# A change to a kernel

A Trainium2 kernel in Tile. Each change is traced through the code before it is run; then its result is given, and at the end why.

## The inputs

From the reference program:

~~~python
kernel_name = 'mk_conv_attn_hybrid_d2_conv_nhwc256_ae8ea6'
~~~

The reference program's inputs, by name, type and shape:

~~~text
x: float32 [4, 32, 96, 256]
L0_conv_t_in_w: float32 [1024, 256]
L0_conv_t_conv_w: float32 [512, 4]
L0_conv_t_conv_b: float32 [512]
L0_conv_t_xproj_w: float32 [48, 512]
L0_conv_t_dt_w: float32 [512, 16]
L0_conv_t_dt_b: float32 [512]
L0_conv_t_A_log: float32 [512, 16]
L0_conv_t_D: float32 [512]
L0_conv_t_out_w: float32 [256, 512]
L0_conv_d_in_w: float32 [1024, 256]
L0_conv_d_conv_w: float32 [512, 4]
L0_conv_d_conv_b: float32 [512]
L0_conv_d_xproj_w: float32 [48, 512]
L0_conv_d_dt_w: float32 [512, 16]
L0_conv_d_dt_b: float32 [512]
L0_conv_d_A_log: float32 [512, 16]
L0_conv_d_D: float32 [512]
L0_conv_d_out_w: float32 [256, 512]
L1_attn_Wt: float32 [256, 32]
L1_attn_Wx: float32 [256, 32]
L1_attn_bh: float32 [32]
L1_attn_Wa: float32 [32, 1]
L1_attn_ba: float32 [1]
L1_ffn_W_gat: float32 [256, 16]
L1_ffn_att_src: float32 [4, 4]
L1_ffn_att_dst: float32 [4, 4]
L1_ffn_b_gat: float32 [16]
L1_ffn_ln_gamma: float32 [16]
L1_ffn_ln_beta: float32 [16]
L1_ffn_W1: float32 [4, 256, 512]
L1_ffn_b1: float32 [4, 512]
L1_ffn_W2: float32 [4, 512, 256]
L1_ffn_b2: float32 [4, 256]
L1_ffn_edge_index: int32 [2, 1048576]
~~~

## The kernel

This version passes the check below. Parts that the changes do not touch are left out, as marked.

~~~python
from contextlib import ExitStack
from itertools import chain
import concourse.bass as bass
import concourse.tile as tile
from concourse import bass_isa, mybir
from concourse._compat import with_exitstack
F32 = mybir.dt.float32
I32 = mybir.dt.int32
U16 = mybir.dt.uint16
BF16 = mybir.dt.bfloat16
AF = mybir.ActivationFunctionType
ALU = mybir.AluOpType
AX = mybir.AxisListType
PSUM = bass.MemoryType.PSUM
P = 128
B, NV, S, C = 4, 32, 96, 256
TOK = NV * S
M = B * TOK
NT = TOK // P
KC = C // P
DI, DS, DR, DCONV = 512, 16, 16, 4
EC = DI // P
GN_G = 32
T = 384
# ... lines 25 to 31 stand in the diff
NQT = P // QU
KQ = TOK // NQT
# ... lines 34 to 40 stand in the diff
HF = HEADS * NEXP
NE = 1048576
EW = NE // P
E1, G1 = 128, 16
EU, EG = 32, 2
NH = M // P
VALID = 1 << 14
ROW = HEADS + HF
class Layer0:
    def __init__(self, ctx, tc, ident, a, x1):
        self.nc = nc = tc.nc
# ... lines 52 to 63 stand in the diff
        nc, wk, ps, const = self.nc, self.wk, self.ps, self.const
        gavg = const.tile([P, P], F32, tag="gavg", name="gavg")
        nc.sync.dma_start(gavg, self.a["gavg"])
        eps = const.tile([P, 1], F32, tag="eps", name="eps")
        nc.vector.memset(eps, 1e-5)
        self.gm = const.tile([P, KC, B], F32, tag="gm", name="gm")
        self.gr = const.tile([P, KC, B], F32, tag="gr", name="gr")
        HB = TOK // 2
        NB = HB // 512
        for b in range(B):
            gm = self.gm[:, :, b]
            mv = wk.tile([P, KC, 2], F32, tag="gmv", name="gmv")
            gv = wk.tile([P, KC], F32, tag="gv", name="gv")
# ... lines 77 to 83 stand in the diff
                nc.vector.bn_aggr(mv[:, k, :], stats.rearrange("p i n s -> p (i n s)"))
            pg = ps.tile([P, T], F32, tag="pp", name="pg")
            nc.tensor.matmul(pg[:, :KC], gavg, mv[:, :, 0], start=True, stop=True)
            nc.vector.tensor_copy(gm, pg[:, :KC])
            nc.vector.tensor_tensor(gv, mv[:, :, 0], gm, ALU.subtract)
            nc.vector.tensor_tensor(gv, gv, gv, ALU.mult)
            nc.vector.tensor_tensor(gv, gv, mv[:, :, 1], ALU.add)
            pg2 = ps.tile([P, T], F32, tag="pp", name="pg2")
# ... lines 92 to 289 stand in the diff
        self.ident, self.x1, self.x2, self.xn2T = ident, x1, x2, xn2T
        self.tab_s, self.tab_a = tab_s, tab_a
        pool = lambda name, bufs, **k: ctx.enter_context(tc.tile_pool(name=name, bufs=bufs, **k))
        const = self.const = pool("atc", 1)
        self.rows, self.th, self.wk = pool("atr", 2), pool("atb", TH_BUFS), pool("atw", 1)
        self.ps_e = pool("ate", PE_BUFS, space=PSUM)
        self.ps_v = pool("atv", PV_BUFS, space=PSUM)
        def load(name, shape, ap):
            t = const.tile(shape, F32, tag=name, name=name)
            nc.sync.dma_start(t, ap)
            return t
        self.wt = load("wt_rep", [P, KC, P], a["wt_rep"].rearrange("(k p) m -> p k m", p=P))
        self.wx = load("wx_rep", [P, KC, P], a["wx_rep"].rearrange("(k p) m -> p k m", p=P))
        self.bh = load("bh_rep", [P, 1], a["bh_rep"])
# ... lines 304 to 310 left out
        self.sel = const.tile([P, QU], F32, tag="sel", name="sel")
        nc.vector.tensor_tensor(self.sel, ident[:, :QU], ident[:, QU:2 * QU], ALU.add)
        for q in range(2, P // QU):
            nc.vector.tensor_tensor(self.sel, self.sel, ident[:, q * QU:(q + 1) * QU], ALU.add)
        self.state = [{} for _ in range(B)]
# ... lines 316 to 322 stand in the diff
    def inverse_roots(self, mv):
        rs = self.rows.tile([P, NT], F32, tag="lrs", name="lrs")
        self.nc.scalar.activation(rs, mv[:, :, 1], AF.Sqrt, bias=self.eps)
        self.nc.vector.reciprocal(rs, rs)
        return rs
    def normalized(self, to, of, mv, rs, n):
        self.nc.vector.tensor_scalar(to, of, mv[:, n, 0:1], rs[:, n:n + 1], ALU.subtract, ALU.mult)
    def statistics(self, mv, n, row):
        st = self.wk.tile([P, 6], F32, tag="lst", name="lst", bufs=2)
        self.nc.vector.bn_stats(st, row)
        self.nc.vector.bn_aggr(mv[:, n, :], st)
    def transposed(self, rows):
        t = self.wk.tile([P, KC, CT * P], F32, tag="xTc", name="xTc")
        pt = self.psum("pt")
        for k in range(KC):
            for i in range(CT):
                c0 = (k * CT + i) * P
                self.nc.tensor.transpose(pt[:, c0:c0 + P], rows[:, i, k * P:(k + 1) * P], self.ident)
        self.nc.vector.tensor_copy(t.rearrange("p k x -> p (k x)"), pt)
        return t
    def keys(self, b):
# ... lines 344 to 420 stand in the diff
        t, u = n // NU, n % NU
        if u == 0:
            s["mx"] = self.wk.tile([P, NU], F32, tag="mx", name="mx", bufs=3)
            s["pvs"] = self.wk.tile([P, NU, C + 1], F32, tag="pvs", name="pvs")
        mx, pvs = s["mx"], s["pvs"]
        nb = self.wk.tile([P, 1], F32, tag="nb", name="nb", bufs=2)
        pes = pe[:, :, :KQ // 2]
        nc.vector.tensor_reduce(mx[:, u:u + 1], pes, AX.XY, ALU.max)
        nc.vector.tensor_tensor(mx[:, u:u + 1], mx[:, u:u + 1], self.ba, ALU.add)
        nc.vector.tensor_tensor(nb, self.ba, mx[:, u:u + 1], ALU.subtract)
        pr = self.wk.tile([P, KQ], F32, tag="pr", name="pr")
        nc.scalar.activation(pr.rearrange("p (j x) -> p j x", j=2), pes, AF.Exp, bias=nb,
                             accum_out=pvs[:, u, C:])
        NK = KQ // P
        pT = self.wk.tile([P, NK, P], F32, tag="pT", name="pT")
        def turn(i0, i1):
            pt = self.psum("ptw")
            for i in range(i0, i1):
                nc.tensor.transpose(pt[:, (i - i0) * P:(i - i0 + 1) * P], pr[:, i * P:(i + 1) * P],
                                    self.ident)
            nc.vector.tensor_copy(pT[:, i0:i1, :].rearrange("p i x -> p (i x)"),
                                  pt[:, :(i1 - i0) * P])
        def values():
            pv = self.psum("pv")
            for i in range(NK):
# ... lines 446 to 455 stand in the diff
        NU = P // QU
        f = self.wk.tile([P, NU], F32, tag="f", name="f", bufs=2)
        x = self.wk.tile([P, C], F32, tag="x", name="x", bufs=2)
        row0 = b * TOK + t * P
        src = self.x1[b].rearrange("v s c -> (v s) c")[t * P:(t + 1) * P, :]
        def factors():
# ... lines 462 to 470 left out
        def factors2():
# ... lines 472 to 476 left out
        def together():
            sf = self.wk.tile([P, NU, QU], F32, tag="sf", name="sf")
            po = self.psum("po")
            for u in range(NU):
# ... lines 481 to 503 stand in the diff
                    nc.tensor.matmul(ph[:, i * HF:(i + 1) * HF], xT[:, k, i * P:(i + 1) * P],
                                     self.wg[:, k, :], start=(k == 0), stop=(k == KC - 1))
            hb = self.wk.tile([P, CT, ROW], F32, tag="hb", name="hb")
            db = self.wk.tile([P, CT, HEADS], F32, tag="db", name="db")
            nc.vector.tensor_copy(hb[:, :, HEADS:],
                                  ph[:, :CT * HF].rearrange("p (n f) -> p n f", f=HF))
            tmp = self.wk.tile([P, CT, HF], F32, tag="gtmp", name="gtmp")
            for rep, dst in ((self.asr, hb), (self.adr, db)):
                nc.vector.tensor_tensor(tmp, hb[:, :, HEADS:],
                                        rep.unsqueeze(1).to_broadcast([P, CT, HF]), ALU.mult)
                nc.vector.tensor_reduce(dst[:, :, 0:HEADS],
                                        tmp.rearrange("p n (h x) -> p n h x", x=NEXP),
# ... lines 516 to 553 stand in the diff
    move = p.tile([P, EW], U16, tag="move", name="move")
    count = p.tile([P, 1], F32, tag="count", name="count")
    nc.vector.tensor_scalar(bit, keep, -1.0, 1.0, ALU.mult, ALU.add)
    nc.vector.tensor_tensor_scan(move, bit, bit, 0.0, ALU.add, ALU.max)
# ... lines 558 to 568 left out
def steps_of(nc, p, count, name):
    most = p.tile([P, 1], F32, tag=f"m_{name}", name=f"m_{name}")
    steps = p.tile([P, 1], I32, tag=f"s_{name}", name=f"s_{name}")
# ... lines 572 to 574 left out
def graph_gates(tc, a, tab_s, tab_a, tab_d, gates):
    nc = tc.nc
    with ExitStack() as ctx:
        const = ctx.enter_context(tc.tile_pool(name="gc", bufs=1))
        def load(name, n):
            t = const.tile([P, n], F32, tag=name, name=name)
            nc.sync.dma_start(t, a[name])
            return t
# ... lines 583 to 604 left out
        acc = const.tile([P, NH, ROW], F32, tag="acc", name="acc")
# ... lines 606 to 629 left out
        with ExitStack() as ectx:
# ... lines 631 to 634 left out
            with tc.tile_pool(name="ge", bufs=2) as p:
# ... lines 636 to 647 left out
            with tc.tile_pool(name="g1", bufs=3) as p, \
                    tc.tile_pool(name="g1p", bufs=1, space=PSUM) as ps:
# ... lines 650 to 711 left out
        with tc.tile_pool(name="gf", bufs=1) as p:
# ... lines 713 to 767 left out
def experts(tc, a, x2, xn2T, gates, out):
    nc = tc.nc
    FC = FF // P
    TB = 512
    NQ = TB // P
    with ExitStack() as ctx:
        const = ctx.enter_context(tc.tile_pool(name="fc", bufs=1))
        io = ctx.enter_context(tc.tile_pool(name="fi", bufs=2))
        hp = ctx.enter_context(tc.tile_pool(name="fh", bufs=2))
        ps_h = ctx.enter_context(tc.tile_pool(name="fp", bufs=4, space=PSUM))
        ps_o = ctx.enter_context(tc.tile_pool(name="fo", bufs=4, space=PSUM))
# ... lines 779 to 794 left out
                h = hp.tile([P, FC, TB], F32, tag="h1", name="h1")
# ... lines 796 to 802 left out
                    po = ps_o.tile([P, TB], F32, tag="po", name="po3")
# ... lines 804 to 815 left out
    dram = ctx.enter_context(tc.tile_pool(name="dram", bufs=1, space=bass.MemoryType.DRAM))
    x1 = [dram.tile([NV, S, C], F32, tag=f"x1_{b}", name=f"x1_{b}") for b in range(B)]
    x2 = dram.tile([M, C], F32, tag="x2", name="x2")
# ... lines 819 to 823 left out
    ident = keep.tile([P, P], F32, tag="ident", name="ident")
# ... lines 825 to 884 left out
~~~

## The check

Each version is built for the chip and then run in the instruction-level simulator with its race detector on. The run must end, and the outputs must be finite and agree with the reference within bounds. A version can fail by a data race, a semaphore race, a deadlock, NaN or inf, wrong values, a read of memory that it has not written, or a refusal by the build. The simulator fills memory that was never written with NaN and refuses most reads of bytes that still belong to an earlier tile. Tile gives a tile its slot at its first write; tiles of one tag take their slots in the order in which the code first writes them, while other ready work may be reordered; a deadlock over slots is found when the kernel is built.

## Change 1, to the kernel above

~~~diff
--- before.py
+++ after.py
@@ -25,7 +25,7 @@
 NF = DR + 2 * DS
 SG = 4
 SB = 2
-PP_BUFS, PY_BUFS, DA_BUFS = 1, 1, 3
+DA_BUFS = 3
 U_ATT = 32
 R_ATT = P // U_ATT
 QU = 32
@@ -34,7 +34,6 @@
 LAG = 2
 CT = 2
 TH_BUFS, PE_BUFS, PV_BUFS = 3, 1, 1
-SPREAD = 0.95
 JB = 512
 NJ = TOK // JB
 HEADS, NEXP, FF = 4, 4, 512
@@ -52,12 +51,12 @@
         self.ident, self.a, self.x1 = ident, a, x1
         pool = lambda name, bufs, **k: ctx.enter_context(tc.tile_pool(name=name, bufs=bufs, **k))
         self.const, self.wk, self.st = pool("l0c", 1), pool("l0w", 1), pool("l0s", 2)
-        self.ps, self.ps_y = pool("l0p", PP_BUFS, space=PSUM), pool("l0y", PY_BUFS, space=PSUM)
+        self.ps, self.ps_u = pool("l0p", 1, space=PSUM), pool("l0u", 1, space=PSUM)
         self.dram = pool("l0d", 1, space=bass.MemoryType.DRAM)
         ps_a = pool("l0a", 1, space=PSUM)
         self.dA = [ps_a.tile([P, 512], F32, tag=f"dA{i}", name=f"dA{i}") for i in range(DA_BUFS)]
         self.turn = 0
-        self.xt = [self.dram.tile([KC, P, NV, S], F32, tag="xt", name="xt", bufs=2)
+        self.xt = [self.dram.tile([KC, P, NV, S], F32, tag="xt", name="xt", bufs=3)
                    for _ in range(B)]
         self.group_norm()
     def group_norm(self):
@@ -77,7 +76,7 @@
             for k in range(KC):
                 stats = wk.tile([P, 2, NB, 6], F32, tag="gst", name="gst")
                 for i in range(2):
-                    xs = self.st.tile([P, HB], F32, tag="h", name="xs")
+                    xs = wk.tile([P, HB], F32, tag="dt", name="xs", bufs=2)
                     nc.sync.dma_start(xs, self.a["xT"][k * P:(k + 1) * P, b, i * HB:(i + 1) * HB])
                     for j in range(NB):
                         nc.vector.bn_stats(stats[:, i, j, :], xs[:, j * 512:(j + 1) * 512])
@@ -92,198 +91,373 @@
             nc.tensor.matmul(pg2[:, :KC], gavg, gv, start=True, stop=True)
             nc.scalar.activation(self.gr[:, :, b], pg2[:, :KC], AF.Sqrt, bias=eps)
         nc.vector.reciprocal(self.gr, self.gr)
-    def weights(self, w, name, keys, bufs=1):
-        nc, t = self.nc, {}
-        def load(key, shape, ap, bufs=bufs):
-            if key in keys:
-                t[key] = self.const.tile(shape, F32, tag=f"w_{key}", name=f"{name}_{key}", bufs=bufs)
-                nc.sync.dma_start(t[key], ap)
+    def weights(self, way, keys, bufs=1):
+        nc, t, w = self.nc, {}, self.a[way]
         w_in = w["in_wT"].rearrange("(k p) e -> p k e", p=P)
-        load("in_x", [P, KC, DI], w_in[:, :, :DI])
-        load("in_z", [P, KC, DI], w_in[:, :, DI:])
-        load("conv", [P, EC, DCONV], w["conv_w"].rearrange("(c p) k -> p c k", p=P))
-        load("convb", [P, EC], w["conv_b"])
-        load("xproj", [P, EC, NF], w["xproj_wT"].rearrange("(c p) f -> p c f", p=P))
-        load("dt", [DR, DI], w["dt_wT"])
-        load("dtb", [P, EC], w["dt_b"])
-        load("A", [P, EC, DS], w["A_log"].rearrange("(c p) s -> p c s", p=P))
-        load("D", [P, EC], w["D"])
-        load("out", [P, EC, C], w["out_wT"].rearrange("(c p) d -> p c d", p=P))
-        if "A" in keys:
-            nc.scalar.activation(t["A"], t["A"], AF.Exp)
-            nc.vector.tensor_scalar(t["A"], t["A"], -1.0, None, ALU.mult)
-        for key in ("xproj", "D", "out"):
-            if key in keys:
-                nc.vector.tensor_scalar(t[key], t[key], 0.5, None, ALU.mult)
-        if "xproj" in keys:
-            b = t["xproj"][:, :, DR:DR + DS]
-            nc.vector.tensor_scalar(b, b, 0.5, None, ALU.mult)
+        aps = {
+            "in_x": ([P, KC, DI], w_in[:, :, :DI]),
+            "in_z": ([P, KC, DI], w_in[:, :, DI:]),
+            "conv": ([P, EC, DCONV], w["conv_w"].rearrange("(c p) k -> p c k", p=P)),
+            "convb": ([P, EC], w["conv_b"]),
+            "xproj": ([P, EC, NF], w["xproj_wT"].rearrange("(c p) f -> p c f", p=P)),
+            "dt": ([DR, DI], w["dt_wT"]),
+            "dtb": ([P, EC], w["dt_b"]),
+            "A": ([P, EC, DS], w["A_log"].rearrange("(c p) s -> p c s", p=P)),
+            "D": ([P, EC], w["D"]),
+            "out": ([P, EC, C], w["out_wT"].rearrange("(c p) d -> p c d", p=P)),
+        }
+        for key in keys:
+            shape, ap = aps[key]
+            t[key] = self.const.tile(shape, F32, tag=f"w_{key}", name=f"{way}_{key}", bufs=bufs)
+            nc.sync.dma_start(t[key], ap)
         return t
-    def front(self, b, way, i, blk):
+    def scale_front(self, t):
+        nc, x = self.nc, t["xproj"]
+        nc.vector.tensor_scalar(x, x, 0.5, None, ALU.mult)
+        nc.vector.tensor_scalar(x[:, :, DR:DR + DS], x[:, :, DR:DR + DS], 0.5, None, ALU.mult)
+    def scale_states(self, t):
+        nc = self.nc
+        nc.scalar.activation(t["A"], t["A"], AF.Exp)
+        nc.vector.tensor_scalar(t["A"], t["A"], -1.0, None, ALU.mult)
+        nc.vector.tensor_scalar(t["D"], t["D"], 0.5, None, ALU.mult)
+    def front(self, blk):
         nc, wk, ps = self.nc, self.wk, self.ps
-        L, ns = (S, T // NV) if way == "t" else (NV, T // NV)
-        blk.update(b=b, way=way, i=i, L=L)
-        if i == 0:
-            self.wf = self.weights(self.a[way], way, ("in_x", "conv", "convb", "xproj", "dt", "dtb"))
-        w = self.wf
-        xin = wk.tile([P, KC, T], F32, tag="xin", name="xin", bufs=2)
+        b, way, i, L = blk["b"], blk["way"], blk["i"], blk["L"]
+        ns = T // NV
+        jobs = {}
+        def at(slot):
+            return lambda f: jobs.setdefault(slot, []).append(f)
+        v = {}
+        @at(0 if way == "t" else 9)
+        def _():
+            v["xin"] = xin = wk.tile([P, KC, T], F32, tag="xin", name="xin", bufs=2)
+            for k in range(KC):
+                if way == "t":
+                    nc.sync.dma_start(xin[:, k, :],
+                                      self.a["xT"][k * P:(k + 1) * P, b, i * T:(i + 1) * T])
+                else:
+                    nc.sync.dma_start(xin[:, k, :].rearrange("p (v s) -> p v s", s=ns),
+                                      self.xt[b][k, :, :, i * ns:(i + 1) * ns])
+            if way == "t":
+                blk["x"] = lambda k: xin[:, k, :]
+            else:
+                blk["x"] = lambda k: xin[:, k, :].rearrange("p (v s) -> p s v", s=ns)
+            blk["xc"] = [None] * EC
         if way == "t":
-            for k in range(KC):
-                nc.sync.dma_start(xin[:, k, :],
-                                  self.a["xT"][k * P:(k + 1) * P, b, i * T:(i + 1) * T])
-                nc.vector.tensor_scalar(xin[:, k, :], xin[:, k, :], self.gm[:, k, b:b + 1],
-                                        self.gr[:, k, b:b + 1], ALU.subtract, ALU.mult)
-            x = blk["x"] = lambda k: xin[:, k, :]
-        else:
-            for k in range(KC):
-                nc.sync.dma_start(xin[:, k, :].rearrange("p (v s) -> p v s", s=ns),
-                                  self.xt[b][k, :, :, i * ns:(i + 1) * ns])
-            x = blk["x"] = lambda k: xin[:, k, :].rearrange("p (v s) -> p s v", s=ns)
-        yield
-        dt = wk.tile([P, EC, T], F32, tag="dt", name="dt", bufs=2)
-        blk["dt"], blk["xc"] = dt, []
-        for e in range(EC):
-            px = ps.tile([P, T], F32, tag="pp", name="px")
-            for k in range(KC):
-                nc.tensor.matmul(px, w["in_x"][:, k, e * P:(e + 1) * P], x(k),
-                                 start=(k == 0), stop=(k == KC - 1))
-            acc = wk.tile([P, T], F32, tag="acc", name="acc", bufs=2)
-            nc.vector.tensor_scalar(acc, px, w["conv"][:, e, DCONV - 1:DCONV],
-                                    w["convb"][:, e:e + 1], ALU.mult, ALU.add)
-            a3 = acc.rearrange("p (q l) -> p q l", l=L)
-            p3 = px.rearrange("p (q l) -> p q l", l=L)
-            for j in range(1, DCONV):
+            @at(8)
+            def _():
+                for k in range(KC):
+                    nc.vector.tensor_scalar(v["xin"][:, k, :], v["xin"][:, k, :],
+                                            self.gm[:, k, b:b + 1], self.gr[:, k, b:b + 1],
+                                            ALU.subtract, ALU.mult)
+        def conv(e, s_mm, s_c0, s_c1, s_th, s_out):
+            @at(s_mm)
+            def _():
+                v["px"] = ps.tile([P, T], F32, tag="pp", name="px")
+                for k in range(KC):
+                    nc.tensor.matmul(v["px"], self.wf["in_x"][:, k, e * P:(e + 1) * P],
+                                     blk["x"](k), start=(k == 0), stop=(k == KC - 1))
+            def tap(j):
+                a3 = v["acc"].rearrange("p (q l) -> p q l", l=L)
+                p3 = v["px"].rearrange("p (q l) -> p q l", l=L)
                 nc.vector.scalar_tensor_tensor(
-                    a3[:, :, j:], p3[:, :, :L - j], w["conv"][:, e, DCONV - 1 - j:DCONV - j],
+                    a3[:, :, j:], p3[:, :, :L - j], self.wf["conv"][:, e, DCONV - 1 - j:DCONV - j],
                     a3[:, :, j:], ALU.mult, ALU.add)
-            yield
-            xc = wk.tile([P, T], F32, tag="xc", name="xc", bufs=2 * EC - 1)
-            nc.scalar.activation(xc, acc, AF.Tanh, scale=0.5)
-            nc.vector.scalar_tensor_tensor(xc, xc, 1.0, acc, ALU.add, ALU.mult)
-            blk["xc"].append(xc)
-            yield
-        pd = ps.tile([P, T], F32, tag="pp", name="pd")
-        for e in range(EC):
-            nc.tensor.matmul(pd[:NF, :], w["xproj"][:, e, :], blk["xc"][e],
-                             start=(e == 0), stop=(e == EC - 1))
-        dbl = wk.tile([NF, T], F32, tag="dbl", name="dbl", bufs=1)
-        nc.vector.tensor_copy(dbl, pd[:NF, :])
-        blk["bc"] = self.dram.tile([2 * DS, T], F32, tag="bc", name="bc", bufs=3)
-        nc.sync.dma_start(blk["bc"], dbl[DR:, :])
-        yield
-        for e in range(EC):
-            pt = ps.tile([P, T], F32, tag="pp", name="pt")
-            nc.tensor.matmul(pt, w["dt"][:, e * P:(e + 1) * P], dbl[:DR, :], start=True, stop=True)
-            nc.vector.tensor_scalar(dt[:, e, :], pt, w["dtb"][:, e:e + 1], None, ALU.add)
-            yield
-        ua = self.st.tile([P, EC, T], F32, tag="h", name="ua")
-        ub = self.st.tile([P, EC, T], F32, tag="h", name="ub")
-        nc.vector.scalar_tensor_tensor(ua, dt, -1.0, dt, ALU.mult, ALU.min)
-        nc.scalar.activation(ua, ua, AF.Exp)
-        nc.gpsimd.tensor_scalar(ub, ua, 1.0, None, ALU.add)
-        nc.vector.scalar_tensor_tensor(ua, ub, 1.0, ua, ALU.subtract, ALU.subtract)
-        nc.scalar.activation(ub, ub, AF.Ln)
-        nc.gpsimd.tensor_tensor(ub, ub, ua, ALU.subtract)
-        nc.vector.scalar_tensor_tensor(dt, dt, 0.0, ub, ALU.max, ALU.add)
-        yield
-    def back(self, blk, step):
+            @at(s_c0)
+            def _():
+                v["acc"] = wk.tile([P, T], F32, tag="acc", name="acc", bufs=2)
+                nc.vector.tensor_scalar(v["acc"], v["px"], self.wf["conv"][:, e, DCONV - 1:DCONV],
+                                        self.wf["convb"][:, e:e + 1], ALU.mult, ALU.add)
+                tap(1)
+            @at(s_c1)
+            def _():
+                tap(2)
+                tap(3)
+                v["acc", e] = v["acc"]
+            @at(s_th)
+            def _():
+                xc = blk["xc"][e] = wk.tile([P, T], F32, tag="xc", name="xc", bufs=EC + 1)
+                nc.scalar.activation(xc, v["acc", e], AF.Tanh, scale=0.5)
+            @at(s_out)
+            def _():
+                xc = blk["xc"][e]
+                nc.vector.scalar_tensor_tensor(xc, xc, 1.0, v["acc", e], ALU.add, ALU.mult)
+        conv(0, 13, 14, 15, 16, 18)
+        conv(1, 19, 20, 21, 22, 24)
+        conv(2, 22, 23, 24, 25, 27)
+        conv(3, 25, 26, 27, 29, 30)
+        @at(31)
+        def _():
+            v["pd"] = ps.tile([P, T], F32, tag="pp", name="pd")
+            for e in range(EC):
+                nc.tensor.matmul(v["pd"][:NF, :], self.wf["xproj"][:, e, :], blk["xc"][e],
+                                 start=(e == 0), stop=(e == EC - 1))
+        @at(32)
+        def _():
+            v["dbl"] = wk.tile([NF, T], F32, tag="acc", name="dbl", bufs=2)
+            nc.vector.tensor_copy(v["dbl"], v["pd"][:NF, :])
+            blk["bc"] = self.dram.tile([2 * DS, T], F32, tag="bc", name="bc", bufs=3)
+            nc.sync.dma_start(blk["bc"], v["dbl"][DR:, :])
+            blk["dt"] = wk.tile([P, EC, T], F32, tag="dt", name="dt", bufs=2)
+            v["ua"] = wk.tile([P, EC, T], F32, tag="ua", name="ua")
+            v["ub"] = wk.tile([P, EC, T], F32, tag="ub", name="ub")
+        def step(e, s_mm, s_out):
+            @at(s_mm)
+            def _():
+                v["pt"] = ps.tile([P, T], F32, tag="pp", name="pt")
+                nc.tensor.matmul(v["pt"], self.wf["dt"][:, e * P:(e + 1) * P], v["dbl"][:DR, :],
+                                 start=True, stop=True)
+            @at(s_out)
+            def _():
+                bias = self.wf["dtb"][:, e:e + 1]
+                nc.vector.tensor_scalar(blk["dt"][:, e, :], v["pt"], bias, None, ALU.add)
+        step(0, 33, 33)
+        step(1, 34, 35)
+        step(2, 36, 36)
+        step(3, 37, 37)
+        @at(38)
+        def _():
+            nc.gpsimd.tensor_scalar(v["ua"], blk["dt"], 0.0, 2.0, ALU.max, ALU.mult)
+            nc.gpsimd.tensor_tensor(v["ua"], blk["dt"], v["ua"], ALU.subtract)
+        @at(40)
+        def _():
+            nc.scalar.activation(v["ua"], v["ua"], AF.Exp)
+        @at(41)
+        def _():
+            nc.gpsimd.tensor_scalar(v["ub"], v["ua"], 1.0, None, ALU.add)
+        @at(42)
+        def _():
+            nc.vector.scalar_tensor_tensor(v["ua"], v["ub"], 1.0, v["ua"], ALU.subtract,
+                                           ALU.subtract)
+        @at(44)
+        def _():
+            nc.scalar.activation(v["ub"], v["ub"], AF.Ln)
+        @at(45)
+        def _():
+            nc.gpsimd.tensor_tensor(v["ub"], v["ub"], v["ua"], ALU.subtract)
+        @at(47)
+        def _():
+            nc.vector.scalar_tensor_tensor(blk["dt"], blk["dt"], 0.0, v["ub"], ALU.max, ALU.add)
+        return jobs
+    def broadcast(self, blk, name, i):
+        t = self.st.tile([P, SB, T], F32, tag=name, name=name)
+        o = i * SB % DS + (DS if name == "bC" else 0)
+        self.nc.sync.dma_start(
+            t, blk["bc"][o:o + SB, :].unsqueeze(0).to_broadcast([P, SB, T]))
+        blk.setdefault(name, {})[i] = t
+    def back(self, blk, then):
         nc, wk, st, ps = self.nc, self.wk, self.st, self.ps
         L = blk["L"]
-        if blk["i"] == 0:
-            for t in self.dA:
-                nc.vector.memset(t[:, :T].rearrange("p (q l) -> p q l", l=L)[:, :, 0:1], 0.0)
-            self.wb = self.weights(self.a[blk["way"]], blk["way"], ("in_z", "A", "D", "out"))
-        w, x, dt = self.wb, blk["x"], blk["dt"]
-        out = blk["out"] = []
+        jobs, later = {}, {}
+        NG = DS // SG
+        HALF = SG // SB
+        y = blk["y"] = [None] * EC
+        z = {}
+        def put(slot, f):
+            where, slot = (jobs, slot) if slot < 48 else (later, slot - 48)
+            where.setdefault(slot, []).append(f)
+        def fetch(name, j):
+            n = EC * NG * HALF
+            if j < n or then:
+                self.broadcast(blk if j < n else then, name, j % n)
         def inner(t):
             return t.rearrange("p (q l) -> p q l", l=L)[:, :, 1:]
+        def decays(e, i):
+            def f():
+                for s in range(2):
+                    dA = self.dA[self.turn % DA_BUFS]
+                    self.turn += 1
+                    z["dA", e, i + s] = dA
+                    nc.scalar.activation(inner(dA[:, :T]), inner(blk["dt"][:, e, :]), AF.Exp,
+                                         scale=blk["w"]["A"][:, e, i + s:i + s + 1])
+            return f
+        def inputs(e, j):
+            def f():
+                dB = z["dB"] = st.tile([P, SB, T], F32, tag="dB", name="dB", bufs=1)
+                nc.vector.tensor_tensor(dB, blk["bB"].pop(j),
+                                        z["dtu"].unsqueeze(1).to_broadcast([P, SB, T]), ALU.mult)
+                fetch("bB", j + 2)
+            return f
+        def scans(e, i, j):
+            def f():
+                h = z["h", j] = st.tile([P, SB, T], F32, tag="h", name="h", bufs=3)
+                for s in range(SB):
+                    nc.vector.tensor_tensor_scan(h[:, s, :], z.pop(("dA", e, i + s))[:, :T],
+                                                 z["dB"][:, s, :], 0.0, ALU.mult, ALU.add)
+            return f
+        def outputs(j):
+            def f():
+                h = z["h", j]
+                nc.gpsimd.tensor_tensor(h, h, blk["bC"].pop(j), ALU.mult)
+                fetch("bC", j + 2)
+            return f
+        def sums(e, j):
+            def f():
+                h0, h1 = z.pop(("h", j)), z.pop(("h", j + 1))
+                nc.gpsimd.tensor_tensor(h0, h0, h1, ALU.add)
+                nc.gpsimd.tensor_tensor(h0[:, 0, :], h0[:, 0, :], h0[:, 1, :], ALU.add)
+                nc.gpsimd.tensor_tensor(y[e], y[e], h0[:, 0, :], ALU.add)
+            return f
+        def begin(e):
+            def f():
+                z["dtu"] = self.ps_u.tile([P, T], F32, tag="dtu", name="dtu")
+                nc.vector.tensor_tensor(z["dtu"], blk["dt"][:, e, :], blk["xc"][e], ALU.mult)
+            return f
+        def skip(e):
+            def f():
+                y[e] = wk.tile([P, T], F32, tag="y", name="y", bufs=EC + 1)
+                nc.gpsimd.tensor_scalar(y[e], blk["xc"][e], blk["w"]["D"][:, e:e + 1], None,
+                                        ALU.mult)
+            return f
+        def gate(e):
+            def f():
+                nc.gpsimd.tensor_tensor(y[e], y[e], z["zs", e], ALU.mult)
+            return f
+        def gate_product(e):
+            def f():
+                z["pz"] = ps.tile([P, T], F32, tag="pp", name="pz")
+                for k in range(KC):
+                    nc.tensor.matmul(z["pz"], blk["w"]["in_z"][:, k, e * P:(e + 1) * P],
+                                     blk["x"](k), start=(k == 0), stop=(k == KC - 1))
+            return f
+        def gate_tanh(e):
+            def f():
+                z["zs", e] = wk.tile([P, T], F32, tag="zs", name="zs")
+                nc.scalar.activation(z["zs", e], z["pz"], AF.Tanh, scale=0.5)
+            return f
+        def gate_out(e):
+            def f():
+                nc.vector.scalar_tensor_tensor(z["zs", e], z["zs", e], 1.0, z["pz"], ALU.add,
+                                               ALU.mult)
+            return f
         for e in range(EC):
-            py = self.ps_y.tile([P, T], F32, tag="py", name="py")
-            dtu = wk.tile([P, T], F32, tag="dtu", name="dtu", bufs=2)
-            nc.gpsimd.tensor_tensor(dtu, dt[:, e, :], blk["xc"][e], ALU.mult)
-            for g in range(DS // SG):
-                h = st.tile([P, SG, T], F32, tag="h", name="h")
-                for s0 in range(0, SG, SB):
-                    i0 = g * SG + s0
-                    bB = st.tile([P, SB, T], F32, tag="bB", name="bB")
-                    bC = st.tile([P, SB, T], F32, tag="bC", name="bC")
-                    for t, o in ((bB, 0), (bC, DS)):
-                        row = blk["bc"][o + i0:o + i0 + SB, :]
-                        nc.sync.dma_start(t, row.unsqueeze(0).to_broadcast([P, SB, T]))
-                    dB = st.tile([P, SB, T], F32, tag="dB", name="dB", bufs=1)
-                    nc.vector.tensor_tensor(dB, bB, dtu.unsqueeze(1).to_broadcast([P, SB, T]),
-                                            ALU.mult)
-                    for s in range(SB):
-                        dA = self.dA[self.turn % DA_BUFS]
-                        self.turn += 1
-                        nc.scalar.activation(inner(dA[:, :T]), inner(dt[:, e, :]), AF.Exp,
-                                             scale=w["A"][:, e, i0 + s:i0 + s + 1])
-                        nc.vector.tensor_tensor_scan(h[:, s0 + s, :], dA[:, :T], dB[:, s, :], 0.0,
-                                                     ALU.mult, ALU.add)
-                    hs = h[:, s0:s0 + SB, :]
-                    nc.gpsimd.tensor_tensor(hs, hs, bC, ALU.mult)
-                n = SG // 2
-                while n:
-                    nc.gpsimd.tensor_tensor(h[:, :n, :], h[:, :n, :], h[:, n:2 * n, :], ALU.add)
-                    n //= 2
-                nc.tensor.matmul(py, self.ident, h[:, 0, :], start=(g == 0),
-                                 stop=(g == DS // SG - 1))
-                step()
-                yield
-            pz = ps.tile([P, T], F32, tag="pp", name="pz")
-            for k in range(KC):
-                nc.tensor.matmul(pz, w["in_z"][:, k, e * P:(e + 1) * P], x(k),
-                                 start=(k == 0), stop=(k == KC - 1))
-            zs = wk.tile([P, T], F32, tag="zs", name="zs", bufs=2)
-            nc.scalar.activation(zs, pz, AF.Tanh, scale=0.5)
-            nc.vector.scalar_tensor_tensor(zs, zs, 1.0, pz, ALU.add, ALU.mult)
-            yv = wk.tile([P, T], F32, tag="yv", name="yv", bufs=EC)
-            nc.vector.scalar_tensor_tensor(yv, blk["xc"][e], w["D"][:, e:e + 1], py,
-                                           ALU.mult, ALU.add)
-            nc.gpsimd.tensor_tensor(yv, yv, zs, ALU.mult)
-            out.append(yv)
+            for g in range(NG):
+                m = e * NG + g
+                s, j, i = 3 * m, HALF * m, g * SG
+                if g == 0:
+                    put(s, begin(e))
+                put(s, inputs(e, j))
+                put(s, decays(e, i))
+                put(s + 1, scans(e, i, j))
+                put(s + 1, inputs(e, j + 1))
+                put(s + 1, decays(e, i + SB))
+                put(s + 2, scans(e, i + SB, j + 1))
+                put(s + 2, outputs(j))
+                put(s + 3, outputs(j + 1))
+                put(s + 3, sums(e, j))
+            put(12 * e + 1, skip(e))
+            put(12 * e + 4, gate_product(e))
+            put(12 * e + 5, gate_tanh(e))
+            put(12 * e + 6, gate_out(e))
+            put(12 * e + 12, gate(e))
+        return jobs, later
     def end(self, blk):
-        nc, wk, ps, w = self.nc, self.wk, self.ps, self.wb
-        b, i, yv = blk["b"], blk["i"], blk["out"]
+        nc, wk, ps = self.nc, self.wk, self.ps
+        b, i, y = blk["b"], blk["i"], blk["y"]
         ns, nv, nq = T // NV, T // S, P // NV
-        if blk["way"] == "t":
-            for k in range(KC):
-                po = ps.tile([P, T], F32, tag="pp", name="po")
-                for e in range(EC):
-                    nc.tensor.matmul(po, w["out"][:, e, k * P:(k + 1) * P], yv[e],
-                                     start=(e == 0), stop=(e == EC - 1))
-                xo = wk.tile([P, T], F32, tag="xo", name="xo", bufs=1)
-                nc.vector.tensor_copy(xo, po)
-                nc.sync.dma_start(self.xt[b][k, :, i * nv:(i + 1) * nv, :],
-                                  xo.rearrange("p (v s) -> p v s", s=S))
-            return
-        for q in range(T // P):
-            s0 = i * ns + q * nq
-            xr = wk.tile([P, C], F32, tag="xr", name="xr", bufs=2)
-            nc.sync.dma_start(xr, self.a["x"][b, :, s0:s0 + nq, :].rearrange("v s c -> s v c"))
-            po = ps.tile([P, T], F32, tag="pp", name="po2")
-            for e in range(EC):
-                nc.tensor.matmul(po[:, :C], yv[e][:, q * P:(q + 1) * P], w["out"][:, e, :],
-                                 start=(e == 0), stop=(e == EC - 1))
-            nc.vector.tensor_tensor(xr, xr, po[:, :C], ALU.add)
-            nc.sync.dma_start(self.x1[b][:, s0:s0 + nq, :].rearrange("v s c -> s v c"), xr)
+        jobs, v = {}, {}
+        def first(k):
+            def f():
+                po = v["po"] = ps.tile([P, T], F32, tag="pp", name="po")
+                w = blk["wo"]["out"]
+                if blk["way"] == "t":
+                    for e in range(EC):
+                        nc.tensor.matmul(po, w[:, e, k * P:(k + 1) * P], y[e],
+                                         start=(e == 0), stop=(e == EC - 1))
+                else:
+                    s0 = i * ns + k * nq
+                    v["xr"] = wk.tile([P, C], F32, tag="xo", name="xr")
+                    nc.sync.dma_start(v["xr"],
+                                      self.a["x"][b, :, s0:s0 + nq, :].rearrange("v s c -> s v c"))
+                    for e in range(EC):
+                        nc.tensor.matmul(po[:, :C], y[e][:, k * P:(k + 1) * P], w[:, e, :],
+                                         start=(e == 0), stop=(e == EC - 1))
+            return f
+        def second(k):
+            def f():
+                if blk["way"] == "t":
+                    xo = wk.tile([P, T], F32, tag="xo", name="xo")
+                    nc.vector.tensor_copy(xo, v["po"])
+                    nc.sync.dma_start(self.xt[b][k, :, i * nv:(i + 1) * nv, :],
+                                      xo.rearrange("p (v s) -> p v s", s=S))
+                else:
+                    s0 = i * ns + k * nq
+                    nc.vector.tensor_tensor(v["xr"], v["xr"], v["po"][:, :C], ALU.add)
+                    nc.sync.dma_start(self.x1[b][:, s0:s0 + nq, :].rearrange("v s c -> s v c"),
+                                      v["xr"])
+            return f
+        for k, (s0, s1) in zip(range(KC if blk["way"] == "t" else T // P),
+                               ((2, 3), (7, 8), (9, 11))):
+            jobs[s0], jobs[s1] = [first(k)], [second(k)]
+        return jobs
     def run(self):
-        order = [(b, way, i) for b in range(B) for way in "td" for i in range(TOK // T)]
-        ahead = None
-        for n, key in enumerate(order):
-            if ahead is None:
-                blk = {}
-                ahead = self.front(*key, blk)
-            for _ in ahead:
-                yield key[0], False, 3.0
-            now, ahead = blk, None
-            if n + 1 < len(order) and (key[1], order[n + 1][1]) != ("t", "d"):
-                blk = {}
-                ahead = self.front(*order[n + 1], blk)
-            for _ in self.back(now, lambda: next(ahead, None) if ahead is not None else None):
-                yield key[0], False, 10.0
-            self.end(now)
-            yield key[0], key[1:] == ("d", TOK // T - 1), 3.0
+        order, NBLK = [], TOK // T
+        for b in range(B):
+            order += [(b, "t", i) for i in range(1 if b else 0, NBLK)]
+            if b + 1 < B:
+                order.append((b + 1, "t", 0))
+            order += [(b, "d", i) for i in range(NBLK)]
+        blocks = [{"b": b, "way": w, "i": i, "L": S if w == "t" else NV} for b, w, i in order]
+        FRONT, STATES = ("in_x", "conv", "convb", "xproj", "dt", "dtb"), ("A", "D", "in_z")
+        def states_weights(blk):
+            blk["w"] = {**self.weights(blk["way"], ("A", "D"), 2), **self.weights(blk["way"], ("in_z",))}
+            self.scale_states(blk["w"])
+        first = blocks[0]
+        self.wf = self.weights(first["way"], FRONT)
+        self.scale_front(self.wf)
+        states_weights(first)
+        def alone(*parts):
+            for slot in range(48):
+                fs = [f for part in parts for f in part.get(slot, [])]
+                for f in fs:
+                    f()
+                if fs:
+                    yield None
+        yield from alone(self.front(first))
+        left, ending = {}, {}
+        for n, blk in enumerate(blocks):
+            then = blocks[n + 1] if n + 1 < len(blocks) else None
+            old = blocks[n - 1] if n else None
+            fresh = then and n + 2 < len(blocks) and blocks[n + 2]["way"] != then["way"]
+            if old is None or old["way"] != blk["way"]:
+                for t in self.dA:
+                    self.nc.vector.memset(
+                        t[:, :T].rearrange("p (q l) -> p q l", l=blk["L"])[:, :, 0:1], 0.0)
+            for j in range(2):
+                for name in ("bB", "bC"):
+                    if not left:
+                        self.broadcast(blk, name, j)
+            breaks = then and (then["way"], then["i"]) == ("d", 0) and then["b"] == blk["b"]
+            jobs, later = self.back(blk, None if breaks else then)
+            ahead = self.front(then) if then and not breaks else {}
+            for slot in range(48):
+                fs = left.get(slot, []) + jobs.get(slot, []) + ending.get(slot, []) + ahead.get(slot, [])
+                for f in fs:
+                    f()
+                if slot == 12:
+                    if old is None or old["way"] != blk["way"]:
+                        blk["wo"] = self.weights(blk["way"], ("out",))
+                        w = blk["wo"]["out"]
+                        self.nc.vector.tensor_scalar(w, w, 0.5, None, ALU.mult)
+                    else:
+                        blk["wo"] = old["wo"]
+                if slot == 42 and then:
+                    if then["way"] == blk["way"]:
+                        then["w"] = blk["w"]
+                    else:
+                        states_weights(then)
+                    if fresh:
+                        self.wf = self.weights(blocks[n + 2]["way"], FRONT)
+                        self.scale_front(self.wf)
+                yield (old["b"] if old and slot == 11 and (old["way"], old["i"]) == ("d", NBLK - 1)
+                       else None)
+            left, ending = later, self.end(blk)
+            if breaks:
+                yield from alone(left, ending)
+                left, ending = {}, {}
+                yield from alone(self.front(then))
+        yield from alone(left, ending)
+        yield blocks[-1]["b"]
 class Attention:
     def __init__(self, ctx, tc, ident, a, x1, x2, xn2T, tab_s, tab_a):
         self.nc = nc = tc.nc
@@ -316,7 +490,7 @@
     def psum(self, name):
         return self.ps_v.tile([P, JB], F32, tag="pv", name=name)
     def tiles_of(self, x, j):
-        t = self.wk.tile([P, CT, C], F32, tag="x4", name="x4")
+        t = self.wk.tile([P, CT, C], F32, tag="x4", name="x4", bufs=2)
         self.nc.sync.dma_start(
             t, x[j * CT * P:(j + 1) * CT * P, :].rearrange("(n p) c -> p n c", p=P))
         return t
@@ -344,77 +518,104 @@
         nc, s = self.nc, self.state[b]
         x1 = self.x1[b].rearrange("v s c -> (v s) c")
         mv = s["mv"] = self.rows.tile([P, NT, 2], F32, tag="mv1", name="mv1")
-        for j in range(NT // CT):
-            x = self.tiles_of(x1, j)
+        N = NT // CT
+        x = self.tiles_of(x1, 0)
+        for j in range(N):
+            ahead = self.tiles_of(x1, (j + 1) % N)
             for i in range(CT):
                 self.statistics(mv, j * CT + i, x[:, i, :])
-            yield 1.0
+            x = ahead
+            yield
         rs = s["rs"] = self.inverse_roots(mv)
-        krep = s["krep"] = self.rows.tile([P, TOK], F32, tag="krep", name="krep")
-        qsel = s["qsel"] = self.rows.tile([P, TOK // R_ATT], F32, tag="qsel", name="qsel")
+        krep = self.rows.tile([P, TOK], F32, tag="krep", name="krep")
+        qsel = self.rows.tile([P, TOK // R_ATT], F32, tag="qsel", name="qsel")
         W = CT * P
-        for j in range(NT // CT):
-            x = self.tiles_of(x1, j)
+        for j in range(N):
+            ahead = self.tiles_of(x1, j + 1) if j + 1 < N else None
             for i in range(CT):
                 self.normalized(x[:, i, :], x[:, i, :], mv, rs, j * CT + i)
+            yield
             xT = self.transposed(x)
-            yield 2.0
+            x = ahead
+            yield
             pq = self.psum("pq")
-            for k in range(KC):
-                nc.tensor.matmul(pq[:, :W], self.wt[:, k, :], xT[:, k, :], start=(k == 0),
-                                 stop=(k == KC - 1))
+            for c0, w in ((0, self.wt), (W, self.wx)):
+                for k in range(KC):
+                    nc.tensor.matmul(pq[:, c0:c0 + W], w[:, k, :], xT[:, k, :], start=(k == 0),
+                                     stop=(k == KC - 1))
             for r in range(R_ATT):
                 rp = slice(r * U_ATT, (r + 1) * U_ATT)
                 nc.vector.tensor_copy(
                     qsel[rp, j * W // R_ATT:(j + 1) * W // R_ATT],
                     pq[rp, :W].rearrange("p (g r) -> p g r", r=R_ATT)[:, :, r])
-            yield 2.0
-            pk = self.psum("pk")
-            for k in range(KC):
-                nc.tensor.matmul(pk[:, :W], self.wx[:, k, :], xT[:, k, :], start=(k == 0),
-                                 stop=(k == KC - 1))
-            nc.vector.tensor_scalar(krep[:, j * W:(j + 1) * W], pk[:, :W], self.bh, None, ALU.add)
-            yield 2.0
-    def values_of(self, b):
+            nc.vector.tensor_scalar(krep[:, j * W:(j + 1) * W], pq[:, W:2 * W], self.bh, None,
+                                    ALU.add)
+            if j == N - 1:
+                s["krep"], s["qsel"] = krep, qsel
+            yield
+    def load_values(self, b):
         s = self.state[b]
         xn = s["xn"] = self.rows.tile([P, NT, C], F32, tag="xn", name="xn", bufs=1)
         src = self.x1[b].rearrange("v s c -> (v s) c").rearrange("(n p) c -> p n c", p=P)
         for q in range(NJ):
             self.nc.sync.dma_start(xn[:, q * 4:(q + 1) * 4, :], src[:, q * 4:(q + 1) * 4, :])
-        for n in range(NT):
-            self.normalized(xn[:, n, :], xn[:, n, :], s["mv"], s["rs"], n)
         s["mv2"] = self.rows.tile([P, NT, 2], F32, tag="mv2", name="mv2")
-    def units(self, b):
-        nc, s = self.nc, self.state[b]
+    def normalize_values(self, b, q):
+        s = self.state[b]
+        for n in range(q * NT // 6, (q + 1) * NT // 6):
+            self.normalized(s["xn"][:, n, :], s["xn"][:, n, :], s["mv"], s["rs"], n)
+    def units(self, side):
+        nc = self.nc
         todo, behind = [], []
         NK = QU // R_ATT
+        PER = TOK // R_ATT
         def scores(pe, k, th):
             for j in range(2):
                 for q in range(NQT):
                     c0 = q * KQ + j * KQ // 2
                     nc.tensor.matmul(pe[q * QU:(q + 1) * QU, j, :KQ // 2], self.wa[:, k, :],
                                      th[:, c0:c0 + KQ // 2], start=(k == 0), stop=(k == NK - 1))
-        for i in range(TOK // R_ATT + LAG):
-            if i < TOK // R_ATT:
+        def beside():
+            while side:
+                try:
+                    return next(side[0])
+                except StopIteration:
+                    side.pop(0)
+        i = 0
+        while i < B * PER + LAG or todo:
+            b, col = divmod(i, PER)
+            if b < B and "krep" not in self.state[b]:
+                yield "wait"
+                beside()
+                continue
+            if b < B:
+                s = self.state[b]
                 th = self.th.tile([P, TOK], F32, tag="th", name="th")
-                nc.scalar.activation(th, s["krep"], AF.Tanh, bias=s["qsel"][:, i:i + 1])
+                nc.scalar.activation(th, s["krep"], AF.Tanh, bias=s["qsel"][:, col:col + 1])
                 behind.append(th)
-            if i == LAG:
-                self.values_of(b)
-            if i >= LAG:
+            yield b
+            busy = None
+            if behind and i >= LAG:
                 n, k = divmod(i - LAG, NK)
                 if k == 0:
                     pe = self.ps_e.tile([P, 2, JB], F32, tag="pe", name="pe")
                 scores(pe, k, behind.pop(0))
                 if k == NK - 1:
                     assert not todo
-                    todo = self.unit_tail(b, n, pe)
-                elif todo:
-                    todo.pop(0)()
-            yield
-        for f in todo:
-            f()
-            yield
+                    todo = self.unit_tail(*divmod(n, TOK // QU), pe)
+                    busy = True
+            if todo and busy is None:
+                busy = todo.pop(0)()
+            if b < B and col == LAG + 3:
+                self.load_values(b)
+            if b < B and LAG + 4 <= col < LAG + 10:
+                self.normalize_values(b, col - LAG - 4)
+            if b and col == LAG + 10:
+                side.append(self.after(b - 1))
+            if busy is None:
+                beside()
+            i += 1
+        side.append(self.after(B - 1))
     def unit_tail(self, b, n, pe):
         nc, s = self.nc, self.state[b]
         NU = P // QU
@@ -446,10 +647,14 @@
                 for q in range(NQT):
                     nc.tensor.matmul(pv[q * QU:(q + 1) * QU, :C], pT[:, i, q * QU:(q + 1) * QU],
                                      s["xn"][:, q * NK + i, :], start=(i == 0), stop=(i == NK - 1))
-            nc.vector.tensor_copy(pvs[:, u, :C], pv[:, :C])
-        steps = [lambda: turn(0, 4), lambda: turn(4, NK), values]
+            s["pv"] = pv
+            return "pv"
+        def kept():
+            nc.vector.tensor_copy(pvs[:, u, :C], s["pv"][:, :C])
+        steps = [lambda: turn(0, 4), lambda: turn(4, NK), values, kept]
         if u == NU - 1:
-            steps += self.tile_tail(b, t, mx, pvs)
+            first, *rest = self.tile_tail(b, t, mx, pvs)
+            steps = steps[:3] + [lambda: (kept(), first())[1]] + rest
         return steps
     def tile_tail(self, b, t, mx, pvs):
         nc, s = self.nc, self.state[b]
@@ -481,23 +686,33 @@
                 nc.vector.tensor_scalar(sf[:, u, :], self.sel, f[:, u:u + 1], None, ALU.mult)
                 nc.tensor.matmul(po[u * QU:(u + 1) * QU, :C + 1], sf[:, u, :], pvs[:, u, :],
                                  start=True, stop=True)
+            s["po"] = po
+            return "po"
+        def outputs():
+            po = s["po"]
             sm = self.wk.tile([P, 1], F32, tag="sm", name="sm", bufs=2)
             nc.vector.reciprocal(sm, po[:, C:C + 1])
             nc.vector.scalar_tensor_tensor(x, po[:, :C], sm, x, ALU.mult, ALU.add)
             self.statistics(s["mv2"], t, x)
             nc.sync.dma_start(self.x2[row0:row0 + P, :], x)
-        return [factors, factors2, together]
+        return [factors, factors2, together, outputs]
     def after(self, b):
         nc, mv = self.nc, self.state[b]["mv2"]
+        N = NT // CT
+        x2 = self.x2[b * TOK:(b + 1) * TOK, :]
+        x = self.tiles_of(x2, 0)
         rs = self.inverse_roots(mv)
-        for j in range(NT // CT):
+        yield
+        for j in range(N):
             rowsd = slice(b * TOK + j * CT * P, b * TOK + (j + 1) * CT * P)
-            x = self.tiles_of(self.x2[b * TOK:(b + 1) * TOK, :], j)
+            ahead = self.tiles_of(x2, j + 1) if j + 1 < N else None
             for i in range(CT):
                 self.normalized(x[:, i, :], x[:, i, :], mv, rs, j * CT + i)
+            yield
             xT = self.transposed(x)
             nc.sync.dma_start(self.xn2T[:, :, rowsd].rearrange("k p m -> p k m"), xT)
-            yield 2.0
+            x = ahead
+            yield
             ph = self.psum("ph")
             for i in range(CT):
                 for k in range(KC):
@@ -516,38 +731,25 @@
                                         AX.X, ALU.add)
             nc.sync.dma_start(self.tab_s[rowsd, :].rearrange("(n p) f -> p n f", p=P), hb)
             nc.sync.dma_start(self.tab_a[rowsd, :].rearrange("(n p) f -> p n f", p=P), db)
-            yield 2.0
+            yield
 def layers(tc, ident, a, x1, x2, xn2T, tab_s, tab_a):
+    E = mybir.EngineType
     with ExitStack() as ctx:
         l0 = Layer0(ctx, tc, ident, a, x1)
         att = Attention(ctx, tc, ident, a, x1, x2, xn2T, tab_s, tab_a)
-        flow = l0.run()
-        def first_layer(b):
-            for _, done, worth in flow:
-                yield worth
-                if done:
-                    return
-        for part in (first_layer(0), att.keys(0)):
-            for _ in part:
-                pass
-        STEPS = TOK // R_ATT
-        for b in range(B):
-            beside, worth = [], 0.0
-            if b > 0:
-                beside.append(att.after(b - 1))
-                worth += 4.0 * NT / CT
-            if b + 1 < B:
-                beside += [first_layer(b + 1), att.keys(b + 1)]
-                worth += TOK // T * 2 * (4 * EC * 10.0 + 3.0) + 14 * 3.0 + 7.0 * NT / CT
-            beside, due = chain(*beside), 0.0
-            for _ in att.units(b):
-                due += worth / (SPREAD * STEPS)
-                while due > 0:
-                    due -= next(beside, worth)
-            for _ in beside:
-                pass
-        for _ in att.after(B - 1):
-            pass
+        flow, side = l0.run(), []
+        with tc.manual_schedule(engines={E.PE, E.Activation, E.DVE, E.Pool}):
+            def slot():
+                done = next(flow, None)
+                if done is not None:
+                    side.append(att.keys(done))
+            while not side:
+                slot()
+            for now in att.units(side):
+                slot()
+            for part in side:
+                for _ in part:
+                    pass
 def packed_edges(nc, p, keep, values):
     go = p.tile([P, EW], U16, tag="go", name="go")
     bit = p.tile([P, EW], U16, tag="bit", name="bit")
~~~

### Trace

1. Hunks in order.
 - Constants: `PP_BUFS`, `PY_BUFS` and `SPREAD` go; `DA_BUFS` stays 3.
 - Layer0 pools: `py` goes and a one-bank pool `l0u` (tag `dtu`) comes; DRAM `xt` goes to 3 bufs. Group-norm `xs` moves to tag `dt`.
 - `weights`, `front`, `back`, `end`, `run`: rewritten, with `front`, `back` and `end` as dictionaries of slots 0..47. Tags include `xin`, `acc` (now also `dbl`), `xc`, `dt`, `ua`, `ub`, `y`, `zs`, `xo`, `bB`, `bC`, `dB`, `h`, `pp`.
 - Attention: `x4` gets 2 bufs, `pq` holds two products, `values` and `together` are split from their PSUM reads, and `units` spans all b.
 - `layers`: manual order on PE, Activation, DVE and Pool.

2. PSUM space. `dA` takes 3 banks, `pp` 1, `dtu` 1, `pe` ([P, 2, 512] fp32) 2 and `pv` 1. That is 8 of 8.

3. With a fixed order, a tile written before its slot's last reader can be a deadlock, as when that reader stands behind the write on the same engine. Does one-buffer `pp` ever overlap? `pz` lives in slots 4-6, 16-18, 28-30, 40-42. `po` lives in 2-3, 7-8, 9-11. `px` lives in 13-15, 19-21, 22-24, 25-27. `pd` is 31-32, and `pt` is 33, 34-35, 36, 37. No two intervals share a slot, so each writer follows the prior reader.

4. `acc`, 2 bufs: e0 14-18, e1 20-24, e2 23-27, e3 26-30, `dbl` 32-37. At most two are alive. `v["px"]` and `v["acc"]` are replaced only after `tap(3)`; for e1 that is slot 21 against 22 and 23.

5. `xc`, 5 bufs. The current block last reads `xc[e]` in `skip(e)` at 12e+1: 1, 13, 25, 37. The next block writes at 16, 22, 25, 29. At 25 the order `jobs.get(slot, []) + ending...+ ahead` puts `skip(2)` first. At 29 exactly five are alive: old `xc[3]` and four new.

6. `y`, 5 bufs: written at 1, 13, 25, 37; the old four are read by `first(k)` at 2, 7, 9. At slot 1 five are alive, and by 13 the old ones are free. `gate(3)` lands on slot 48, hence `left` slot 0, after its `sums`, before `end` reads at slot 2. `zs` lives 12e+5 to 12e+12, and the next write is at 12e+17.

7. Scan chain for m=0: slot 0 `begin`, `inputs`, `decays` (banks 0, 1); slot 1 `scans` read 0 and 1 before `decays` writes 2 and 0; slot 2 reads 2 and 0; slot 3 writes 1 and 2. For m=15, `scans` ends at 47, and only `outputs(31)`, `sums` and `gate` spill. `dB` with one buffer is rewritten after its scans, since `put(s + 1, scans...)` precedes `inputs`. `h` has at most two or three alive in three slots. `dtu` is last read at 12e+10 and rewritten at 12e+12.

8. Are the first columns of `dA` zero when L changes? The memset runs at the start of a block whose way differs from the old one; no spilled job touches `dA`, and `inner` never writes those columns. This closes.

9. `bB`/`bC`: `fetch` counts to n = 4*4*2 = 32. `inputs(30)` at 45 fetches index 0 of `then`, whose `bc` was written at 32. `outputs(31)` in `left` slot 0 fetches `bC` 1, popped at slot 3. Offset `i * SB % DS` gives 0, 2..14, matching `g*SG`. At the break (3,t,7) nothing is prefetched, `left` is emptied, and the next block's `if not left` loads both.

10. Weights. `wf` for a changed way loads at slot 42, after the last front use at 37. For n=7, `then`=(1,t,0) and blocks[9]=(0,d,0), so d weights arrive before block 8 runs that front. At the break they were loaded one block earlier. `in_z` is last read at 40. `A` is still read at 46, and its 2 bufs cover that. `out` loads at slot 12, after `end`'s last use at 9. The halvings of xproj, its B part, D and out are all kept.

11. `xt`: front of (b,d,0) reads at slot 9 of block (b+1,t,0); `end` of (b,t,7) stores at 3 and 8 of that block. For b=3, `alone(left, ending)` precedes the front. xt[3] is first written in block (2,d,0), long after xt[0] was read.

12. Operands. Pool now handles `ua`, `y`, `h` and `zs`, all SBUF; the Trainium skill's PSUM page bars GpSimd from PSUM, and `dtu` and `pz` are touched only by other engines. DVE ops take at most one PSUM tensor (`dtu`, `dA`, `px` or `pz`). `dt - 2*max(dt,0)` equals -|dt|, the old `min(-dt, dt)`.

13. Attention `pv`, one buffer. `values` returns "pv", so `busy` blocks `beside()` until `kept`; "po" does likewise. Could the "wait" branch slip in between? It can start only at i=768b. There i-1-LAG = 765 mod 768, so k=5, and the pending tail is u=2 with four steps, spent at k=3. `todo` is empty, so nothing is open.

14. The last unit has 3+1+3 = 7 steps in k=0..6, so `assert not todo` holds. `pvs`, one buffer, is last read in `together` at k=5 and replaced at k=7. `xn`, one buffer: old `values` at col 4, load at col 5, normalize at 6..11, first new `values` at col 12.

15. `lrs`, 2 bufs, shared by `keys` and `after`: K_b is read to col 11 of b; `after(b-1)` joins at col 12. K0, K1, A0, K2 never need three alive. `krep` and `mv1` alternate safely, as keys(b+2) begins a whole item later.

16. Both products of `pq` share a bank. The first group stops before the second's start flag; the PSUM page says that clears bits and not data. `x4` holds only current and ahead, with no interleaving since `side` runs one generator at a time. For items 0 to 2 `keys(done)` is made at slot 11, after the last `x1` store in that slot; for item 3 it is made at the final yield, after `alone(left, ending)`. `after(B-1)` is appended once, since the loop ends at i=3081, before col 12.

17. SBUF, bytes per partition.
 - Layer0 work was 49664+27648 = 77312 and is now 52224+24576 = 76800. A and D add about 288 and `x4` adds 2048, net about +1.8 KB.
 - Visible total: Layer0 work 76800 plus group-norm scraps 224 and constants 16416 = 93440; `th` 36864; rows 56256; attention work about 19650; its constants about 3550; ident 512. That makes about 210270 against about 212,800 usable.
 - The remaining `keep` tiles are in left-out lines, so the total cannot be finished. The visible part fits.

18. Weighing. No certain fault appears: every one-buffer tile closes in issue order, and the new schedule is topological in program order. The riskiest access is `pq` written into `pv` beside an unread `pv`; `if busy is None: beside()` closes it, along with the empty `todo` at i=768b. Residual risk is the tight SBUF total with its unseen part, and a slot deadlock. The forecast is a pass.

Verdict before the run: it passes the check (chance of passing: 80 in 100).

### Result

The version passed the check. It also gave the right result on a Trainium2 chip.

## Why change 1 passed

A near version produced NaN or inf:

~~~text
NonfiniteError: xt_97 has 6144 nan elements, 12.5%
~~~

From that version to this one:

~~~diff
--- before.py
+++ after.py
@@ -407,8 +407,12 @@
         self.scale_front(self.wf)
         states_weights(first)
-        for slot, fs in sorted(self.front(first).items()):
-            for f in fs:
-                f()
-            yield None
+        def alone(*parts):
+            for slot in range(48):
+                fs = [f for part in parts for f in part.get(slot, [])]
+                for f in fs:
+                    f()
+                if fs:
+                    yield None
+        yield from alone(self.front(first))
         left, ending = {}, {}
         for n, blk in enumerate(blocks):
@@ -420,10 +424,11 @@
                     self.nc.vector.memset(
                         t[:, :T].rearrange("p (q l) -> p q l", l=blk["L"])[:, :, 0:1], 0.0)
-            if old is None:
-                for j in range(2):
-                    for name in ("bB", "bC"):
+            for j in range(2):
+                for name in ("bB", "bC"):
+                    if not left:
                         self.broadcast(blk, name, j)
-            jobs, later = self.back(blk, then)
-            ahead = self.front(then) if then else {}
+            breaks = then and (then["way"], then["i"]) == ("d", 0) and then["b"] == blk["b"]
+            jobs, later = self.back(blk, None if breaks else then)
+            ahead = self.front(then) if then and not breaks else {}
             for slot in range(48):
                 fs = left.get(slot, []) + jobs.get(slot, []) + ending.get(slot, []) + ahead.get(slot, [])
@@ -448,8 +453,10 @@
                        else None)
             left, ending = later, self.end(blk)
-        for slot in range(12):
-            for f in left.get(slot, []) + ending.get(slot, []):
-                f()
-            yield blocks[-1]["b"] if slot == 11 else None
+            if breaks:
+                yield from alone(left, ending)
+                left, ending = {}, {}
+                yield from alone(self.front(then))
+        yield from alone(left, ending)
+        yield blocks[-1]["b"]
 class Attention:
     def __init__(self, ctx, tc, ident, a, x1, x2, xn2T, tab_s, tab_a):
~~~

The riskiest place is the last batch item. For b below 3, `order.append((b + 1, "t", 0))` puts a block between (b,t,7) and (b,d,0). The front of (b,d,0) loads `self.xt[b]` at slot 9 of that block, after `end` of (b,t,7) stored at slots 3 and 8. Item 3 has no such block.

The near version ran `ahead = self.front(then) if then else {}` there too. The load of `xt[3]` was then issued in block (3,t,7), while that block's own `end` ran only in the next one.

The message fits this. One load covers 128 · 32 · 12 = 49152 elements. The missing block holds T // S = 4 of 32 views, so 128 · 4 · 12 = 6144 elements are NaN, 12.5%.

The added lines set `breaks` for exactly this pair, keep its front out of `ahead`, and run `alone(left, ending)` before `alone(self.front(then))`. Passing `None` to `back` stops a prefetch from a `bc` not yet written, and `if not left` issues those broadcasts at the next block.

The deciding rule comes from the code and the message: Tile orders a read only after writes already traced, and unwritten memory holds NaN.

The trace in hindsight. The forecast was right. Step 11 decided it: it placed the `xt` read at slot 9 after the stores at 3 and 8, and named `alone(left, ending)` for b=3. Step 9 closed the matching `bc` prefetch.

No step of it fails. Recounted: 8 PSUM banks, 76800 bytes of Layer0 work and stream tiles, seven tail steps ending at k=6, and loop end at i=3081.

Step 18 ranked `pq` against an unread `pv` as riskiest, while the near version's run broke at the item 3 boundary.

Step 17 left the SBUF total open because of left-out lines. The pass settles that the build found space and no slot deadlock, and the chip run gave the right result.

To carry over. When a software pipeline delays a block's stores into the next block, check each place where the next block's prologue loads those stores, above all the last item, where the filler block between producer and consumer is missing.
